# Value copies moved from the Vector engine to the Scalar engine, the first-layer bias moved to GpSimd, and the Vector and Scalar loops reordered

A Trainium2 kernel in raw Bass, reviewed for correctness before it was run.

## The reference

~~~python
import numpy as np
import jax
import jax.numpy as jnp
def _softmax(x, axis=-1):
    return jax.nn.softmax(x, axis=axis)
def _gelu(x):
    return jax.nn.gelu(x, approximate=True)
def _silu(x):
    return jax.nn.silu(x)
def _sigmoid(x):
    return jax.nn.sigmoid(x)
def _layernorm(x, axis=-1, eps=1e-05):
    m = jnp.mean(x, axis=axis, keepdims=True)
    v = jnp.var(x, axis=axis, keepdims=True)
    return (x - m) / jnp.sqrt(v + eps)
def _scatter_add(tgt, idx, src, axis=0):
    return tgt.at[idx].add(src)
def _segment_sum(src, seg, n):
    return jax.ops.segment_sum(src, seg, n)
kernel_name = 'mk_prb_d1_jaxref_r8_33e034'
def setup_inputs(seed: int=0):
    np.random.seed(seed)
    _w = jnp.asarray
    def _L0_attn_setup():
        import jax, jax.numpy as jnp
        import numpy as np
        B, N, DIM = (2, 256, 128)
        HEADS, DHEAD = (16, 64)
        GNN_DEPTH = 2
        EPS = 1e-05
        def layer_norm(x, gamma):
            mu = jnp.mean(x, axis=-1, keepdims=True)
            var = jnp.var(x, axis=-1, keepdims=True)
            return (x - mu) / jnp.sqrt(var + EPS) * gamma
        key = jax.random.key(seed)
        ks = jax.random.split(key, 12)
        hd = HEADS * DHEAD
        s = lambda fan: 1.0 / np.sqrt(fan)
        return {'x': jax.random.normal(ks[0], (B, N, DIM), dtype=jnp.float32), 'gamma_in': jnp.ones((DIM,), dtype=jnp.float32), 'Wq': jax.random.normal(ks[1], (DIM, hd), dtype=jnp.float32) * s(DIM), 'Wk': jax.random.normal(ks[2], (DIM, hd), dtype=jnp.float32) * s(DIM), 'Wv': jax.random.normal(ks[3], (DIM, hd), dtype=jnp.float32) * s(DIM), 'gnn_w': jax.random.normal(ks[4], (GNN_DEPTH, DHEAD, DHEAD), dtype=jnp.float32) * s(DHEAD), 'gnn_b': jnp.zeros((GNN_DEPTH, DHEAD), dtype=jnp.float32), 'lin_w': jax.random.normal(ks[5], (DHEAD, DHEAD), dtype=jnp.float32) * s(DHEAD), 'lin_b': jnp.zeros((DHEAD,), dtype=jnp.float32), 'Wo': jax.random.normal(ks[6], (hd, DIM), dtype=jnp.float32) * s(hd), 'gamma_out': jnp.ones((DIM,), dtype=jnp.float32)}
    _L0_attn_in = _L0_attn_setup()
    def _L0_ffn_setup():
        import jax, jax.numpy as jnp
        import numpy as np
        D_MODEL, FF_DIM = (128, 256)
        N_SHARED, N_ROUTED, TOP_K = (1, 8, 2)
        BATCH, SEQ = (2, 256)
        key = jax.random.key(seed)
        ks = jax.random.split(key, 8)
        init = lambda k, shape: jax.random.normal(k, shape, jnp.float32) * 0.02
        x = jax.random.normal(ks[0], (BATCH, SEQ, D_MODEL), jnp.float32)
        Wg = init(ks[1], (D_MODEL, N_ROUTED))
        Ws1 = init(ks[2], (D_MODEL, FF_DIM))
        Ws3 = init(ks[3], (D_MODEL, FF_DIM))
        Ws2 = init(ks[4], (FF_DIM, D_MODEL))
        We1 = init(ks[5], (N_ROUTED, D_MODEL, FF_DIM))
        We3 = init(ks[6], (N_ROUTED, D_MODEL, FF_DIM))
        We2 = init(ks[7], (N_ROUTED, FF_DIM, D_MODEL))
        return {'x': x, 'Wg': Wg, 'Ws1': Ws1, 'Ws3': Ws3, 'Ws2': Ws2, 'We1': We1, 'We3': We3, 'We2': We2}
    _L0_ffn_in = _L0_ffn_setup()
    _d = {'L0_attn_x': _L0_attn_in['x'], 'L0_attn_gamma_in': _L0_attn_in['gamma_in'], 'L0_attn_Wq': _L0_attn_in['Wq'], 'L0_attn_Wk': _L0_attn_in['Wk'], 'L0_attn_Wv': _L0_attn_in['Wv'], 'L0_attn_gnn_w': _L0_attn_in['gnn_w'], 'L0_attn_gnn_b': _L0_attn_in['gnn_b'], 'L0_attn_lin_w': _L0_attn_in['lin_w'], 'L0_attn_lin_b': _L0_attn_in['lin_b'], 'L0_attn_Wo': _L0_attn_in['Wo'], 'L0_attn_gamma_out': _L0_attn_in['gamma_out'], 'L0_ffn_Wg': _L0_ffn_in['Wg'], 'L0_ffn_Ws1': _L0_ffn_in['Ws1'], 'L0_ffn_Ws3': _L0_ffn_in['Ws3'], 'L0_ffn_Ws2': _L0_ffn_in['Ws2'], 'L0_ffn_We1': _L0_ffn_in['We1'], 'L0_ffn_We3': _L0_ffn_in['We3'], 'L0_ffn_We2': _L0_ffn_in['We2']}
    _x0 = _d['L0_attn_x']
    _d['L0_attn_x'] = jax.random.normal(jax.random.fold_in(jax.random.key(seed), 1), (8, 256, 128), dtype=_x0.dtype)
    del _x0
    return _d
def reference(L0_attn_x, L0_attn_gamma_in, L0_attn_Wq, L0_attn_Wk, L0_attn_Wv, L0_attn_gnn_w, L0_attn_gnn_b, L0_attn_lin_w, L0_attn_lin_b, L0_attn_Wo, L0_attn_gamma_out, L0_ffn_Wg, L0_ffn_Ws1, L0_ffn_Ws3, L0_ffn_Ws2, L0_ffn_We1, L0_ffn_We3, L0_ffn_We2):
    def _L0_attn_ref(x, gamma_in, Wq, Wk, Wv, gnn_w, gnn_b, lin_w, lin_b, Wo, gamma_out):
        import jax, jax.numpy as jnp
        import numpy as np
        B, N, DIM = (2, 256, 128)
        HEADS, DHEAD = (16, 64)
        GNN_DEPTH = 2
        EPS = 1e-05
        def layer_norm(x, gamma):
            mu = jnp.mean(x, axis=-1, keepdims=True)
            var = jnp.var(x, axis=-1, keepdims=True)
            return (x - mu) / jnp.sqrt(var + EPS) * gamma
        b, n, _ = x.shape
        scale = DHEAD ** (-0.5)
        xn = layer_norm(x, gamma_in)
        q = (xn @ Wq).reshape(b, n, HEADS, DHEAD).transpose(0, 2, 1, 3) * scale
        k = (xn @ Wk).reshape(b, n, HEADS, DHEAD).transpose(0, 2, 1, 3)
        v = (xn @ Wv).reshape(b, n, HEADS, DHEAD).transpose(0, 2, 1, 3)
        sim = jnp.einsum('bhid,bhjd->bhij', q, k)
        mask_value = -jnp.finfo(sim.dtype).max
        causal_mask = jnp.triu(jnp.ones((n, n), dtype=bool), k=1)
        sim = jnp.where(causal_mask, mask_value, sim)
        attn = jax.nn.softmax(sim.astype(jnp.float32), axis=-1)
        out = jnp.einsum('bhij,bhjd->bhid', attn, v)
        adj = attn.reshape(b * HEADS, n, n)
        adj = jnp.clip(adj + jnp.eye(n, dtype=adj.dtype), 0.0, 1.0)
        deg = jnp.sum(adj, axis=-1, keepdims=True)
        feats = v.reshape(b * HEADS, n, DHEAD)
        for l in range(GNN_DEPTH):
            h = feats @ gnn_w[l] + gnn_b[l]
            h = jnp.einsum('bij,bjd->bid', adj, h) / deg
            feats = jax.nn.gelu(h + feats, approximate=False)
        gnn_out = feats @ lin_w + lin_b
        out = out + gnn_out.reshape(b, HEADS, n, DHEAD)
        out = out.transpose(0, 2, 1, 3).reshape(b, n, HEADS * DHEAD)
        return layer_norm(out @ Wo, gamma_out)
    def _L0_ffn_ref(x, Wg, Ws1, Ws3, Ws2, We1, We3, We2):
        import jax, jax.numpy as jnp
        import numpy as np
        D_MODEL, FF_DIM = (128, 256)
        N_SHARED, N_ROUTED, TOP_K = (1, 8, 2)
        BATCH, SEQ = (2, 256)
        B, S, d = x.shape
        E = Wg.shape[1]
        xf = x.reshape(-1, d)
        T = xf.shape[0]
        gates = jax.nn.sigmoid(xf @ Wg)
        vals, idx = jax.lax.top_k(gates, TOP_K)
        vals = vals / vals.sum(axis=-1, keepdims=True)
        w = jnp.zeros((T, E), x.dtype).at[jnp.arange(T)[:, None], idx].add(vals)
        shared = jax.nn.silu(xf @ Ws1) * (xf @ Ws3) @ Ws2
        h = jax.nn.silu(jnp.einsum('td,edf->tef', xf, We1)) * jnp.einsum('td,edf->tef', xf, We3)
        routed = jnp.einsum('tef,efd,te->td', h, We2, w)
        out = (shared + routed) / (N_SHARED + TOP_K)
        return out.reshape(B, S, d)
    x = L0_attn_x
    xn = _layernorm(x, axis=-1)
    x = x + _L0_attn_ref(xn, L0_attn_gamma_in, L0_attn_Wq, L0_attn_Wk, L0_attn_Wv, L0_attn_gnn_w, L0_attn_gnn_b, L0_attn_lin_w, L0_attn_lin_b, L0_attn_Wo, L0_attn_gamma_out) + _L0_ffn_ref(xn, L0_ffn_Wg, L0_ffn_Ws1, L0_ffn_Ws3, L0_ffn_Ws2, L0_ffn_We1, L0_ffn_We3, L0_ffn_We2)
    return x
_drawn_inputs = setup_inputs
def setup_inputs(seed=0):
    import zlib
    import numpy as np
    out = dict(_drawn_inputs(seed))
    spreads = {'L0_attn_gamma_in': (1.0, 0.2),
     'L0_attn_gnn_b': (0.0, 0.1),
     'L0_attn_lin_b': (0.0, 0.1),
     'L0_attn_gamma_out': (1.0, 0.2)}
    factors = {'L0_ffn_Wg': 8.0,
     'L0_ffn_Ws1': 8.0,
     'L0_ffn_Ws3': 8.0,
     'L0_ffn_Ws2': 8.0,
     'L0_ffn_We1': 8.0,
     'L0_ffn_We3': 8.0,
     'L0_ffn_We2': 8.0}
    for name, (base, spread) in spreads.items():
        noise = np.random.default_rng([zlib.crc32(name.encode()), seed]).standard_normal(out[name].shape)
        drawn = base * np.exp(spread * noise) if base else spread * noise
        out[name] = jnp.asarray(drawn.astype(out[name].dtype))
    for name, factor in factors.items():
        out[name] = (out[name] * factor).astype(out[name].dtype)
    return out
~~~

## The kernel before

This version passed the check below.

Parts that the change does not touch are left out, as marked.

~~~python
from contextlib import ExitStack
import concourse.bass as bass
from concourse import mybir
from concourse.alu_op_type import AluOpType as ALU
F32 = mybir.dt.float32
F32R = mybir.dt.float32r
U32 = mybir.dt.uint32
ACT = mybir.ActivationFunctionType
AX_X = mybir.AxisListType.X
P = 128
T = 2
H, DH = 16, 64
PAIRS = H // 2
E = 9
C = 2
VHW = 2 * DH + 2
BANKS = 8
STACKS = 2
EPS = 1e-5
MASKED = -3.0e38
def product_jobs():
    jobs = []
# ... lines 23 to 40 left out
    jobs += two("layer2", 1) + up(8) + [("x_turn", 0), ("down", 7)] + two("weigh2", 1)
    stack = lambda p: ("stack", p)
    part = lambda p: ("out", p)
    jobs += [("gates", 1), ("qm", PAIRS), stack(0), ("qm", PAIRS + 1), stack(1), ("down", 8), stack(2), part(0), part(1)]
    jobs += [stack(3), part(2), stack(4), part(3), stack(5), part(4), stack(6), part(5), stack(7)]
    jobs += [("scores", H), part(6), ("scores", H + 1), part(7), ("out_turn", 0)]
    return jobs
ORDER = product_jobs()
JOBS = [job for job in ORDER if job[0] != "out" or job[1] == 0]
SLOTS = -(-len(JOBS) // BANKS) * BANKS
READ_BY = {
    "gates": "gates_taken", "qm": "qm_split", "vh": "vh_copied", "scores": "scores_masked",
    "turn": "et_copied", "layer1": "layer1_copied", "gate_up": "silu_made", "up": "hidden_made",
    "down": "down_added", "layer2": "z_copied", "weigh2": "weigh2_scaled", "stack": "stack_split",
    "x_turn": "xt_split", "out": "y_copied", "out_turn": "y_normed",
}
AHEAD = {"gates": 1, "gates_taken": 1, "qm": 2, "qm_copied": 2, "qm_split": 2, "scores": 2, "out_turn": 1}
VECTOR_LINKS = 30
PER_SEQ = {
    "gates": 1, "qm": PAIRS, "vh": PAIRS, "scores": H, "turn": H, "layer1": H, "gate_up": E, "up": E,
    "down": E, "layer2": 4, "weigh2": 4, "stack": PAIRS, "x_turn": 1, "out": PAIRS, "out_turn": 1,
    "gates_taken": 1, "ez_done": 1, "qm_copied": PAIRS, "exp_done": 2 * H, "et_copied": H, "layer1_copied": H,
    "tanh_done": E, "gelu1_done": 2, "z_copied": 4, "gelu2_done": 2, "stack_copied": PAIRS,
    "xt_copied": 1, "y_copied": 1,
    "vh_copied": PAIRS, "scores_masked": H, "negmax_done": PAIRS, "diag_set": PAIRS, "silu_made": E,
    "hidden_made": E, "down_added": E, "norms_done": 2, "layer1_sum": 2,
    "weigh2_scaled": 4, "y_normed": 1, "var_eps": 3, "xa_done": 1, "chain": VECTOR_LINKS, "qm_split": PAIRS,
    "stack_split": PAIRS, "xt_split": 1, "x_taken": 1,
    "values_out": 2, "f1_biased": 2, "layer2_sum": 2, "rstd_done": 3, "result_done": 1,
    "pool_chain": 3,
    "result_left": 1,
}
def build(nc, x, gamma_in, Wq, Wk, Wv, gnn_w, gnn_b, lin_w, lin_b, Wo, gamma_out,
          Wg, Ws1, Ws3, Ws2, We1, We3, We2, out):
    B = x.shape[0]
    DM = x.shape[2]
    F = C * P
    FE = E * F
    assert x.shape[1] == T * P and DM == P
    with ExitStack() as ctx:
        def sb(name, shape, dt=F32):
            return ctx.enter_context(nc.sbuf_tensor(name, shape, dt))
# ... lines 83 to 86 left out
        sem = {n: ctx.enter_context(nc.semaphore(n)) for n in PER_SEQ}
        once = {n: ctx.enter_context(nc.semaphore(n)) for n in (
            "ld_x0", "x_loaded", "ld_q", "ld_v", "ld_g", "ld_o", "ld_e", "ld_raw", "pool_setup", "setup_product",
            "act_setup", "dve_setup", "vh_w_split", "ffn_w_split", "o_w_split", "pool_link",
            "counters_set", "stored", "first_var_eps", "first_rstd", "first_xa", "dve_chain")}
# ... lines 92 to 97 left out
        psum = ctx.enter_context(nc.psum_tensor("psum", [P, BANKS, 512], F32))
# ... lines 99 to 101 left out
                i += PER_SEQ[kind]
            return psum[:, slot[kind, i] % BANKS, :]
        ident = sb("ident", [P, P])
        mask1 = sb("mask1", [P, 2 * P])
        mask0 = mask1[:, P:2 * P]
        rank = sb("rank", [P, 8])
        minus_half = sb("minus_half", [P, T])
        gamma_col = sb("gamma_col", [P, 1])
        gamma_out_row = sb("gamma_out_row", [P, P])
        b1_row = sb("b1_row", [P, 2 * DH])
        b2_row = sb("b2_row", [P, DH])
        lin_b_col = sb("lin_b_col", [DH, 1])
        w2_2 = sb("w2_2", [P, P])
        m_w = halves("m_w", [P, H, P])
        vh_w = halves("vh_w", [P, H, 2 * DH])
        o_w = halves("o_w", [P, H, P])
        out_bias = sb("out_bias", [P, 1])
        wg = halves("wg", [P, 8])
        w_gate = halves("w_gate", [P, E, F])
        w_up = halves("w_up", [P, E, F])
        w_down = sb("w_down", [P, E, C, P])
        x_in = sb("x_in", [P, T, P])
        xn = sb("xn", [P, T, P])
        xa_t0 = sb("xa_t0", [P, P])
        xa_t = halves("xa_t", [P, T * P])
        xn_t = halves("xn_t", [P, T * P])
        stats = sb("stats", [P, T, 6])
        mv = sb("mv", [P, T, 2])
        var_eps = sb("var_eps", [P, T])
        rstd = sb("rstd", [P, T])
        qm0 = sb("qm0", [P, 2, 2, P])
        qm1 = halves("qm1", [P, 2, 2, P])
        vh = sb("vh", [P, T, H, VHW])
        work = sb("work", [P, PAIRS * T * P])
        ex = work[:, 0:4 * 3 * P].rearrange("p (h k j) -> p h k j", h=4, k=3)
        mx = sb("mx", [P, H, T])
        negmax = sb("negmax", [P, H, T])
        D = sb("D", [P, H, T])
# ... lines 140 to 177 left out
        block = ctx.enter_context(nc.Block())
        def bc(ap, n):
            return ap.unsqueeze(len(ap.shape)).to_broadcast(list(ap.shape) + [n])
        def heads_t(ap):
            return ap.rearrange("p h t -> p t h")
        LOADS = dict(ld_x0=1, ld_q=2, ld_v=7, ld_g=3, ld_o=3, ld_e=3, ld_raw=4)
        def loaded(eng, name):
            eng.wait_ge(once[name], 16 * LOADS[name])
        @block.sync
        def _(sp):
            sp.dma_start(x_in[:], x_dram[0]).then_inc(once["ld_x0"], 16)
            sp.dma_start(wq, Wq).then_inc(once["ld_q"], 16)
            sp.dma_start(wv, Wv).then_inc(once["ld_v"], 16)
            sp.wait_ge(once["pool_setup"], 3)
            for n in range(2):
                for k, w in ((0, w1_2), (1, w2_2)):
                    sp.dma_start(w[n * DH:(n + 1) * DH, n * DH:(n + 1) * DH], gnn_w[k]).then_inc(once["ld_v"], 16)
            sp.dma_start(b1_row[:, DH:2 * DH], gnn_b[0].partition_broadcast(P)).then_inc(once["ld_v"], 16)
            sp.dma_start(s_raw[:, 0, :], Ws1).then_inc(once["ld_raw"], 16)
            sp.dma_start(s_raw[:, 1, :], Ws3).then_inc(once["ld_raw"], 16)
            sp.dma_start(u_raw, We3.rearrange("e d f -> d e f")).then_inc(once["ld_raw"], 16)
            sp.dma_start(w_down[:, 0], Ws2.rearrange("(c p) d -> p c d", p=P)).then_inc(once["ld_e"], 16)
            sp.dma_start(w_down[:, 1:5], We2[0:4].rearrange("e (c p) d -> p e c d", p=P)).then_inc(once["ld_e"], 16)
            sp.dma_start(w_down[:, 5:9], We2[4:8].rearrange("e (c p) d -> p e c d", p=P)).then_inc(once["ld_e"], 16)
            for n in sem:
                sp.sem_inc(sem[n], 1)
            sp.sem_inc(once["counters_set"], 1)
            with sp.Fori(0, B) as b:
                need(sp, b, "result_done", 1)
                sp.dma_start(out_dram[(b + B - 1) % B], yn).then_inc(once["stored"], 16)
                sp.wait_ge(once["stored"], b * 16 + 16)
                sp.sem_inc(sem["result_left"], 1)
                need(sp, b, "x_taken", 1)
                sp.dma_start(x_in[:], x_dram[(b + 1) % B]).then_inc(once["x_loaded"], 16)
            need(sp, B, "result_done", 1)
            sp.dma_start(out_dram[B - 1], yn).then_inc(once["stored"], 16)
            sp.wait_ge(once["stored"], 16 * (B + 1))
            sp.wait_ge(once["x_loaded"], 16 * B)
        SETUP = (["x_turn"] + ["w_turn"] * 6 + ["m"] * 4 + ["vw1"] * 2 + ["lin_turn"] + ["lin_wo"] * 4 + ["bias"])
        first = {k: SETUP.index(k) for k in SETUP}
# ... lines 218 to 243 left out
        def turned_by_act(src):
            nc.scalar.activation(xa_t[0][:], src[:, 0:T * P], ACT.Copy, scale=gamma_col[:, 0:1])
            return nc.scalar.copy(xn_t[0][:], src[:, T * P:2 * T * P])
        def turned_by_dve(src):
            nc.vector.scalar_tensor_tensor(out=xa_t[1][:], in0=src[:, 0:T * P], scalar=gamma_col[:, 0:1],
                                           in1=plain(xa_t[0][:]), op0=ALU.mult, op1=ALU.subtract)
            nc.vector.tensor_tensor(xn_t[1][:], src[:, T * P:2 * T * P], plain(xn_t[0][:]), ALU.subtract)
            return nc.vector.tensor_scalar(xa_t0[:], src[:, 0:P], gamma_col[:, 0:1], None, ALU.mult)
        @block.gpsimd
        def _(pool):
            pool.memset(w1_2, 0.0).then_inc(once["pool_setup"], 1)
            pool.memset(w2_2[:], 0.0).then_inc(once["pool_setup"], 1)
            pool.memset(b1_row[:], 0.0).then_inc(once["pool_setup"], 1)
            pool.memset(minus_half[:], -0.5)
            pool.memset(ffn[:], 0.0)
            pool.memset(mask1[:], 0.0)
            pool.memset(vh[:, :, :, 2 * DH:VHW], 1.0)
            pool.memset(ones, 1.0).then_inc(once["pool_setup"], 1)
            pool.iota(rank[:], pattern=[[-1, 8]], base=8, channel_multiplier=0,
                      allow_small_or_imprecise_dtypes=True)
            pool.wait_ge(once["pool_setup"], 4)
            pool.affine_select(out=ident[:], in_=ones, compare_op=ALU.is_equal, fill=0.0, base=0,
                               pattern=[[-1, P]], channel_multiplier=1)
            pool.affine_select(out=mask1[:, P:2 * P], in_=mask1[:, P:2 * P], compare_op=ALU.is_ge,
                               fill=MASKED, base=0, pattern=[[-1, P]],
                               channel_multiplier=1).then_inc(once["pool_setup"], 1)
            for n in range(2):
                pool.wait_ge(once["first_var_eps"], n + 1)
                pool.tensor_tensor(rstd[:], var_eps[:], minus_half[:], ALU.pow).then_inc(once["first_rstd"], 1)
            split_count = [0]
            def split(pair, raw, signal):
# ... lines 275 to 279 left out
                if signal:
                    ins.then_inc(once[signal], 1)
            loaded(pool, "ld_v")
            split([w[:] for w in wg], wg_raw, None)
            split([w[:, :, 0:DH] for w in vh_w], wv.rearrange("p (h d) -> p h d", h=H), "vh_w_split")
# ... lines 285 to 292 left out
            def rstd_of(b, n):
                need(pool, b, "var_eps", n + 1)
                pool.tensor_tensor(rstd[:], var_eps[:], minus_half[:], ALU.pow).then_inc(sem["rstd_done"], 1)
            pool.wait_ge(once["counters_set"], 1)
            def finish(b):
                rstd_of(b, 0)
                need(pool, b, "down_added", 0)
                need(pool, b, "y_normed", 1)
                pool.tensor_tensor(yn, yn, gamma_out_row[:].unsqueeze(1).to_broadcast([P, T, P]),
                                   ALU.mult).then_inc(sem["pool_chain"], 1)
                need(pool, b, "pool_chain", 1)
                pool.tensor_tensor(yn, yn, ffn[:], ALU.add).then_inc(sem["result_done"], 1)
            with pool.Fori(0, B) as b:
                finish(b)
                rstd_of(b, 1)
                rstd_of(b, 2)
                for hf in range(2):
                    hs = slice(hf * PAIRS, (hf + 1) * PAIRS)
                    need(pool, b, "norms_done", hf + 1)
                    pool.tensor_tensor(vo[:, :, hs], vh[:, :, hs, 0:DH], bc(heads_t(kV[:, hs]), DH), ALU.mult)
                    values = of[:, hs, :, 0:DH].rearrange("p h t d -> p t h d")
                    pool.tensor_tensor(values, values,
                                       bc(heads_t(rD[:, hs]), DH), ALU.mult).then_inc(sem["pool_chain"], 1)
                    need(pool, b, "pool_chain", hf + 2)
                    pool.tensor_tensor(values, values, vo[:, :, hs], ALU.add).then_inc(sem["values_out"], 1)
                for hf in range(2):
                    hs = slice(hf * PAIRS, (hf + 1) * PAIRS)
                    need(pool, b, "layer2", 2 * hf + 2)
                    pool.tensor_tensor(f1[:, :, hs, :], f1[:, :, hs, :],
                                       b2_row[:].unsqueeze(1).unsqueeze(1).to_broadcast([P, T, PAIRS, DH]),
                                       ALU.add).then_inc(sem["f1_biased"], 1)
                for hf in range(2):
                    hs = slice(hf * PAIRS, (hf + 1) * PAIRS)
                    need(pool, b, "weigh2_scaled", 2 * hf + 2)
                    need(pool, b, "f1_biased", hf + 1)
                    pool.tensor_tensor(h2[:, :, hs, :], h2[:, :, hs, :], f1[:, :, hs, :],
                                       ALU.add).then_inc(sem["layer2_sum"], 1)
            finish(B)
        @block.scalar
        def _(act):
# ... lines 333 to 336 left out
            act.dma_start(lin_b_col[:], lin_b.rearrange("(p o) -> p o", o=1)).then_inc(once["ld_o"], 16)
            act.dma_start(b2_row[:], gnn_b[1].partition_broadcast(P)).then_inc(once["ld_g"], 16)
            act.dma_start(gamma_out_row[:], gamma_out.partition_broadcast(P)).then_inc(once["ld_g"], 16)
            act.dma_start(wg_raw, Wg).then_inc(once["ld_v"], 16)
            act.dma_start(g_raw, We1.rearrange("e d f -> d e f")).then_inc(once["ld_raw"], 16)
            loaded(act, "ld_g")
            for n in range(len(SETUP)):
                if by_act(n):
# ... lines 345 to 350 left out
                    ins.then_inc(once["act_setup"], 1)
            def read(b, kind, n):
                need(act, b, kind, n + 1)
                return bank(kind, 0 if kind == "out" else n)
            def copy_qm(b, p):
                need(act, b, "qm", p + 1)
                src = bank("qm", p).rearrange("p (a n) -> p a n", a=2)
                if b is not None:
                    need(act, b, "scores", 2 * p - 2)
                nc.scalar.copy(qm0[:, p % 2], src[:, :, 0:P])
                nc.scalar.copy(qm1[0][:, p % 2], src[:, :, P:2 * P]).then_inc(sem["qm_copied"], 1)
            def take_gates(src):
                nc.scalar.copy(z_exp[:], src[:, 0:T * 8].rearrange("p (t e) -> p t e", t=T)
                               ).then_inc(sem["gates_taken"], 1)
            def exp_gates(b):
                need(act, b, "gates_taken", 1)
                nc.scalar.activation(ez[:], z_exp[:], ACT.Exp, scale=-1.0).then_inc(sem["ez_done"], 1)
            def exps(b, h):
                need(act, b, "negmax_done", h // 2 + 1)
                for t in range(T):
                    blocks = slice(0, 1) if t == 0 else slice(1, 3)
                    e = ex[:, h % 4, blocks, :].rearrange("p k j -> p (k j)")
                    nc.scalar.activation(e, e, ACT.Exp, bias=negmax[:, h, t:t + 1], scale=1.0,
                                         accum_out=D[:, h, t:t + 1]).then_inc(sem["exp_done"], 1)
            def copy_et(b, h):
                src = read(b, "turn", h)
                nc.scalar.copy(et[:, h, :], src[:, 0:3 * P]).then_inc(sem["et_copied"], 1)
            def copy_l1(b, h):
                src = read(b, "layer1", h)
                if h == 0:
                    act.wait_ge(once["o_w_split"], 1)
                nc.scalar.copy(l1[:, h, :, :], src[:, 0:T * VHW].rearrange("p (t d) -> p t d", t=T)
                               ).then_inc(sem["layer1_copied"], 1)
            def tanh(b, e):
                src = read(b, "gate_up", e)
                need(act, b, "down", max(e - 1, 0))
                nc.scalar.activation(hid[:, e % 2, :], src, ACT.Tanh, scale=0.5).then_inc(sem["tanh_done"], 1)
            def gelu1(b, hf):
                hs = slice(hf * PAIRS, (hf + 1) * PAIRS)
                need(act, b, "layer1_sum", hf + 1)
                nc.scalar.activation(f1[:, :, hs, :], h1[:, :, hs, :], ACT.Gelu).then_inc(sem["gelu1_done"], 1)
            def gelu2(b, hf):
                hs = slice(hf * PAIRS, (hf + 1) * PAIRS)
                need(act, b, "layer2_sum", hf + 1)
                nc.scalar.activation(of[:, hs, :, DH:2 * DH].rearrange("p h t d -> p t h d"), h2[:, :, hs, :],
                                     ACT.Gelu).then_inc(sem["gelu2_done"], 1)
            def copy_z(b, g):
                src = read(b, "layer2", g)
                nc.scalar.copy(zt[:, 2 * g:2 * g + 2, :].rearrange("p q n -> p (q n)"), src
                               ).then_inc(sem["z_copied"], 1)
            def copy_stack(b, p):
                src = read(b, "stack", p)
                if p >= STACKS:
                    need(act, b, "out", p - STACKS + 1)
                nc.scalar.copy(of_t[0][:, p % STACKS, :], src).then_inc(sem["stack_copied"], 1)
            act.wait_ge(once["counters_set"], 1)
            need(act, None, "gates", 2)
            take_gates(bank("gates", 1))
            copy_qm(None, PAIRS)
            copy_qm(None, PAIRS + 1)
            with act.Fori(0, B) as b:
                need(act, b, "norms_done", 0)
                need(act, b, "values_out", 0)
                exps(b, 0)
                exps(b, 1)
                exp_gates(b)
                for s in range(PAIRS):
                    if s >= 1:
                        copy_et(b, 2 * s - 2)
                        copy_et(b, 2 * s - 1)
                    if s + 1 < PAIRS:
                        exps(b, 2 * s + 2)
                        exps(b, 2 * s + 3)
                    if s + 2 < PAIRS:
                        copy_qm(b, s + 2)
                    if s >= 2:
                        tanh(b, s - 2)
                    if s >= 1:
                        copy_l1(b, 2 * s - 2)
                        copy_l1(b, 2 * s - 1)
                copy_et(b, H - 2)
                copy_et(b, H - 1)
                tanh(b, 6)
                gelu1(b, 0)
                copy_l1(b, H - 2)
                copy_l1(b, H - 1)
                copy_z(b, 0)
# ... lines 438 to 442 left out
                tanh(b, 8)
                turned_by_act(read(b, "x_turn", 0)).then_inc(sem["xt_copied"], 1)
                gelu2(b, 0)
                take_gates(read(b, "gates", 1))
                copy_qm(b, PAIRS)
                copy_stack(b, 0)
                copy_qm(b, PAIRS + 1)
                copy_stack(b, 1)
                gelu2(b, 1)
# ... lines 452 to 457 left out
        def _(dve):
            V = nc.vector
            carried = [0]
            def carry_wait():
                carried[0] += 1
                return V.memset(carrier[:, carried[0] - 1:carried[0]], 0.0)
            def mean_var(n, src, link):
                for t in range(T):
                    ins = V.bn_stats(stats[:, t, :], src(t))
# ... lines 467 to 470 left out
                link(ins)
                return V.tensor_scalar(var_eps[:], mv[:, :, 1], EPS, None, ALU.add)
            def normed(dst, src):
                for t in range(T):
                    ins = V.tensor_scalar(dst(t), src(t), mv[:, t, 0:1], rstd[:, t:t + 1], ALU.subtract, ALU.mult)
                return ins
            links = [0]
# ... lines 478 to 481 left out
            loaded(dve, "ld_x0")
            mean_var(0, lambda t: x_in[:, t, :], link_once).then_inc(once["first_var_eps"], 1)
            dve.wait_ge(once["first_rstd"], 1)
            link_once(normed(lambda t: xn[:, t, :], lambda t: x_in[:, t, :]))
            mean_var(1, lambda t: xn[:, t, :], link_once).then_inc(once["first_var_eps"], 1)
            dve.wait_ge(once["first_rstd"], 2)
            normed(lambda t: xa[:, t, :], lambda t: xn[:, t, :]).then_inc(once["first_xa"], 1)
            loaded(dve, "ld_g")
            loaded(dve, "ld_v")
            dve.wait_ge(once["pool_setup"], 5)
            for n in range(len(SETUP)):
                if by_dve(n):
                    dve.wait_ge(once["setup_product"], n + 1)
                    if by_act(n):
                        emptied_by_act = sum(map(by_act, range(n + 1)))
                        dve.wait_ge(once["act_setup"], emptied_by_act)
                    if SETUP[n] == "x_turn":
                        ins = turned_by_dve(psum[:, n % BANKS, :])
                    else:
                        for hi, lo, src, scale in setup_targets(n):
                            if lo is None:
                                ins = V.tensor_copy(hi, src)
                            else:
                                ins = V.scalar_tensor_tensor(out=lo, in0=src, scalar=scale, in1=plain(hi),
                                                             op0=ALU.mult, op1=ALU.subtract)
                    ins.then_inc(once["dve_setup"], 1)
            def read(b, kind, n):
                need(dve, b, kind, n + 1)
                return bank(kind, n)
            def mask_scores(b, p):
                for h in (2 * p, 2 * p + 1):
                    src = read(b, "scores", h)
                    need(dve, b, "turn", max(h - 3, 0))
                    carry_wait()
                    V.tensor_tensor_reduce(ex[:, h % 4, 0, :], src[:, 0:P], mask0, 1.0, MASKED,
                                           ALU.add, ALU.max, mx[:, h, 0:1])
                    V.tensor_tensor_reduce(ex[:, h % 4, 1:3, :].rearrange("p k j -> p (k j)"), src[:, P:3 * P], mask1[:], 1.0, MASKED,
                                           ALU.add, ALU.max, mx[:, h, 1:2]).then_inc(sem["scores_masked"], 1)
                need(dve, b, "scores_masked", 2 * p + 2)
                V.tensor_scalar(negmax[:, 2 * p:2 * p + 2, :], mx[:, 2 * p:2 * p + 2, :], -1.0, None,
                                ALU.mult).then_inc(sem["negmax_done"], 1)
            def split_qm(b, p):
                need(dve, b, "qm_copied", p + 1)
                src = bank("qm", p).rearrange("p (a n) -> p a n", a=2)
                V.tensor_tensor(qm1[1][:, p % 2], src[:, :, P:2 * P], plain(qm1[0][:, p % 2]),
                                ALU.subtract).then_inc(sem["qm_split"], 1)
            def split_stack(b, p):
                need(dve, b, "stack_copied", p + 1)
                V.tensor_tensor(of_t[1][:, p % STACKS, :], bank("stack", p), plain(of_t[0][:, p % STACKS, :]),
                                ALU.subtract).then_inc(sem["stack_split"], 1)
            def copy_vh(b, n):
                q, t = n // 2, n % 2
                need(dve, b, "values_out", 0)
                src = read(b, "vh", n)
                V.tensor_tensor(vh[:, t, 4 * q:4 * q + 4, 0:2 * DH], src.rearrange("p (h d) -> p h d", h=4),
                                b1_row[:].unsqueeze(1).to_broadcast([P, 4, 2 * DH]),
                                ALU.add).then_inc(sem["vh_copied"], 1)
            def set_diagonal(b, p):
                need(dve, b, "exp_done", 4 * p + 4)
                carry_wait()
                r = 2 * (p % 2)
                V.copy_predicated(ex[:, r:r + 2, 0:3:2, :],
                                  ident[:].bitcast(U32).unsqueeze(1).unsqueeze(1).to_broadcast([P, 2, 2, P]),
                                  bc(D[:, 2 * p:2 * p + 2, :], P)).then_inc(sem["diag_set"], 1)
            def norms(b, hf, link):
                hs = slice(hf * PAIRS, (hf + 1) * PAIRS)
                need(dve, b, "layer1_copied", PAIRS * (hf + 1))
                V.reciprocal(rG[:, hs], l1[:, hs, :, 2 * DH])
                link(V.reciprocal(rD[:, hs], D[:, hs]))
                link(V.tensor_tensor(kV[:, hs], l1[:, hs, :, 2 * DH], rD[:, hs], ALU.mult))
                V.tensor_scalar(kV[:, hs], kV[:, hs], -1.0, 1.0, ALU.mult, ALU.add).then_inc(sem["norms_done"], 1)
            def scale_layer1(b, hf, link):
                hs = slice(hf * PAIRS, (hf + 1) * PAIRS)
                if hf == 0:
                    need(dve, b, "gelu2_done", 0)
                link(V.tensor_tensor(h1[:, :, hs, :], l1[:, hs, :, DH:2 * DH].rearrange("p h t d -> p t h d"),
                                     bc(heads_t(rG[:, hs]), DH), ALU.mult))
                V.tensor_tensor(h1[:, :, hs, :], h1[:, :, hs, :], vh[:, :, hs, 0:DH],
                                ALU.add).then_inc(sem["layer1_sum"], 1)
            def choose(b, part, link):
                need(dve, b, "ez_done", 1)
                g, m, s1, o1, g2, s2, o2 = (gw[:, i] for i in range(7))
                v1, v2, p1, p2, den, rden = (gv[:, i] for i in range(6))
                ranks = rank[:].unsqueeze(1).to_broadcast([P, T, 8])
                if part == 0:
                    link(V.tensor_scalar(g, ez[:], 1.0, None, ALU.add))
                    link(V.reciprocal(gates[:], g))
                    link(V.tensor_reduce(v1, gates[:], AX_X, ALU.max))
                    link(V.tensor_tensor(m, gates[:], bc(v1, 8), ALU.is_equal))
                    link(V.tensor_tensor(s1, m, ranks, ALU.mult))
                    link(V.tensor_reduce(p1, s1, AX_X, ALU.max))
                    link(V.tensor_tensor(o1, s1, bc(p1, 8), ALU.is_equal))
                elif part == 1:
                    link(V.scalar_tensor_tensor(out=g2, in0=o1, scalar=-4.0, in1=gates[:], op0=ALU.mult, op1=ALU.add))
                    link(V.tensor_reduce(v2, g2, AX_X, ALU.max))
                    link(V.tensor_tensor(m, g2, bc(v2, 8), ALU.is_equal))
                    link(V.tensor_tensor(s2, m, ranks, ALU.mult))
                    link(V.tensor_reduce(p2, s2, AX_X, ALU.max))
                    link(V.tensor_tensor(o2, s2, bc(p2, 8), ALU.is_equal))
                else:
                    V.tensor_tensor(den, v1, v2, ALU.add)
                    link(V.tensor_tensor(m, o1, o2, ALU.add))
                    V.reciprocal(rden, den)
# ... lines 585 to 587 left out
            def hidden(b, e):
                g = bank("gate_up", e)
                need(dve, b, "tanh_done", e + 1)
                V.scalar_tensor_tensor(out=hid[:, e % 2, :], in0=hid[:, e % 2, :], scalar=1.0, in1=g,
                                       op0=ALU.add, op1=ALU.mult).then_inc(sem["silu_made"], 1)
                u = read(b, "up", e)
                need(dve, b, "silu_made", e + 1)
                V.tensor_tensor(hid[:, e % 2, :], hid[:, e % 2, :], u, ALU.mult).then_inc(sem["hidden_made"], 1)
            def add_down(b, e):
                src = read(b, "down", e)
                if e == 0:
                    need(dve, b, "result_done", 1)
                    V.scalar_tensor_tensor(out=ffn[:], in0=src[:, 0:T * P].rearrange("p (t d) -> p t d", t=T),
                                           scalar=0.5 / 3.0, in1=x_in[:], op0=ALU.mult,
                                           op1=ALU.add).then_inc(sem["down_added"], 1)
                    need(dve, b, "down_added", 1)
                    carry_wait().then_inc(sem["x_taken"], 1)
# ... lines 605 to 611 left out
            def scale_weigh2(b, n):
# ... lines 613 to 615 left out
                V.tensor_tensor(h2[:, t, hs, :], src.rearrange("p (h d) -> p h d", h=PAIRS),
                                bc(rG[:, hs, t], DH), ALU.mult).then_inc(sem["weigh2_scaled"], 1)
            dve.wait_ge(once["counters_set"], 1)
            split_qm(None, PAIRS)
# ... lines 620 to 628 left out
            def finish_stats(b, link):
                need(dve, b, "out_turn", 1)
                mean_var(2, lambda t: y[:, t * P:(t + 1) * P], link).then_inc(sem["var_eps"], 1)
            def finish_norm(b):
                need(dve, b, "result_left", 0)
                need(dve, b, "rstd_done", 1)
                normed(lambda t: yn[:, t, :], lambda t: y[:, t * P:(t + 1) * P]).then_inc(sem["y_normed"], 1)
            with dve.Fori(0, B) as b:
                link = linker(b)
                mask_scores(b, 0)
                finish_stats(b, link)
                set_diagonal(b, 0)
                for s in range(PAIRS):
                    if s + 1 < PAIRS:
                        mask_scores(b, s + 1)
                    if s == 0:
                        finish_norm(b)
                    copy_vh(b, s)
                    if s + 2 < PAIRS:
                        split_qm(b, s + 2)
                    if s >= 2:
                        hidden(b, s - 2)
                    if s + 1 < PAIRS:
                        set_diagonal(b, s + 1)
                    if s >= 3:
                        add_down(b, s - 3)
                    if s < 3:
                        choose(b, s, link)
                    if s == 4:
                        dve.wait_ge(once["x_loaded"], b * 16 + 16)
                        mean_var(0, lambda t: x_in[:, t, :], link).then_inc(sem["var_eps"], 1)
                    if s == 5:
                        need(dve, b, "rstd_done", 2)
                        link(normed(lambda t: xn[:, t, :], lambda t: x_in[:, t, :]))
                        mean_var(1, lambda t: xn[:, t, :], link).then_inc(sem["var_eps"], 1)
                        norms(b, 0, link)
                    if s == 6:
                        need(dve, b, "rstd_done", 3)
                        normed(lambda t: xa[:, t, :], lambda t: xn[:, t, :]).then_inc(sem["xa_done"], 1)
                        scale_layer1(b, 0, link)
                hidden(b, 6)
                norms(b, 1, link)
                scale_layer1(b, 1, link)
                add_down(b, 5)
                hidden(b, 7)
                scale_weigh2(b, 0)
                scale_weigh2(b, 1)
                add_down(b, 6)
                hidden(b, 8)
                add_down(b, 7)
                need(dve, b, "xt_copied", 1)
                turned_by_dve(bank("x_turn", 0)).then_inc(sem["xt_split"], 1)
# ... lines 681 to 685 left out
                split_stack(b, 1)
                add_down(b, 8)
                for p in range(2, 8):
                    split_stack(b, p)
                assert count[0] == VECTOR_LINKS, count[0]
                count[0] = 0
            finish_stats(B, linker(B))
            finish_norm(B)
        @block.tensor
        def _(pe):
            def setup_bank(n):
                if n >= BANKS:
                    emptied(pe, n - BANKS)
                return psum[:, n % BANKS, :]
            pe.wait_ge(once["pool_setup"], 5)
            pe.wait_ge(once["first_xa"], 1)
            for n, kind in enumerate(SETUP):
                k = n - first[kind]
                dst = setup_bank(n)
                if kind == "x_turn":
                    for j, src in enumerate((xa, xn)):
                        for t in range(T):
                            ins = pe.transpose(dst[:, (2 * j + t) * P:(2 * j + t + 1) * P], src[:, t, :], ident[:])
                elif kind == "w_turn":
                    if k == 0:
                        loaded(pe, "ld_q")
                    if k == 4:
                        loaded(pe, "ld_v")
                    w = (wq, wk, wv)[k // 2]
                    for j in range(4):
# ... lines 716 to 860 left out
_INS = ["x", "gamma_in", "Wq", "Wk", "Wv", "gnn_w", "gnn_b", "lin_w", "lin_b", "Wo", "gamma_out"]
_FFN = ["Wg", "Ws1", "Ws3", "Ws2", "We1", "We3", "We2"]
def kernel(**inputs):
# ... lines 864 to 868 left out
    for name in ["L0_attn_" + n for n in _INS] + ["L0_ffn_" + n for n in _FFN]:
        a = np.ascontiguousarray(inputs[name])
        arrays[f"in_{name}"] = a
        args.append(nc.dram_tensor(f"in_{name}", a.shape, mybir.dt.from_np(a.dtype), kind="ExternalInput").ap())
    out = nc.dram_tensor("out", inputs["L0_attn_x"].shape, F32, kind="ExternalOutput").ap()
# ... lines 874 to 877 left out
~~~

## The change

The change takes load off the Vector engine by letting the Scalar engine copy each `vh` product out of PSUM with no bias added. Because each adjacency row divided by its degree sums to one, the first GNN bias need not pass through the weighting. GpSimd therefore writes `v + b1` into `h1` ahead of time, and the Vector engine adds the weighed product to it. The Vector and Scalar loops are rotated so that score masking, exponentials and PSUM evacuations start earlier.

~~~diff
--- before.py
+++ after.py
@@ -58,16 +58,17 @@
 VECTOR_LINKS = 30
 PER_SEQ = {
     "gates": 1, "qm": PAIRS, "vh": PAIRS, "scores": H, "turn": H, "layer1": H, "gate_up": E, "up": E,
     "down": E, "layer2": 4, "weigh2": 4, "stack": PAIRS, "x_turn": 1, "out": PAIRS, "out_turn": 1,
+    "vh_copied": PAIRS,
     "gates_taken": 1, "ez_done": 1, "qm_copied": PAIRS, "exp_done": 2 * H, "et_copied": H, "layer1_copied": H,
     "tanh_done": E, "gelu1_done": 2, "z_copied": 4, "gelu2_done": 2, "stack_copied": PAIRS,
     "xt_copied": 1, "y_copied": 1,
-    "vh_copied": PAIRS, "scores_masked": H, "negmax_done": PAIRS, "diag_set": PAIRS, "silu_made": E,
+    "scores_masked": H, "negmax_done": PAIRS, "diag_set": PAIRS, "silu_made": E,
     "hidden_made": E, "down_added": E, "norms_done": 2, "layer1_sum": 2,
     "weigh2_scaled": 4, "y_normed": 1, "var_eps": 3, "xa_done": 1, "chain": VECTOR_LINKS, "qm_split": PAIRS,
     "stack_split": PAIRS, "xt_split": 1, "x_taken": 1,
-    "values_out": 2, "f1_biased": 2, "layer2_sum": 2, "rstd_done": 3, "result_done": 1,
+    "v_biased": 2, "values_out": 2, "f1_biased": 2, "layer2_sum": 2, "rstd_done": 3, "result_done": 1,
     "pool_chain": 3,
     "result_left": 1,
 }
 def build(nc, x, gamma_in, Wq, Wk, Wv, gnn_w, gnn_b, lin_w, lin_b, Wo, gamma_out,
@@ -107,9 +108,9 @@
         rank = sb("rank", [P, 8])
         minus_half = sb("minus_half", [P, T])
         gamma_col = sb("gamma_col", [P, 1])
         gamma_out_row = sb("gamma_out_row", [P, P])
-        b1_row = sb("b1_row", [P, 2 * DH])
+        b1_row = sb("b1_row", [P, DH])
         b2_row = sb("b2_row", [P, DH])
         lin_b_col = sb("lin_b_col", [DH, 1])
         w2_2 = sb("w2_2", [P, P])
         m_w = halves("m_w", [P, H, P])
@@ -187,13 +188,13 @@
         def _(sp):
             sp.dma_start(x_in[:], x_dram[0]).then_inc(once["ld_x0"], 16)
             sp.dma_start(wq, Wq).then_inc(once["ld_q"], 16)
             sp.dma_start(wv, Wv).then_inc(once["ld_v"], 16)
-            sp.wait_ge(once["pool_setup"], 3)
+            sp.wait_ge(once["pool_setup"], 2)
             for n in range(2):
                 for k, w in ((0, w1_2), (1, w2_2)):
                     sp.dma_start(w[n * DH:(n + 1) * DH, n * DH:(n + 1) * DH], gnn_w[k]).then_inc(once["ld_v"], 16)
-            sp.dma_start(b1_row[:, DH:2 * DH], gnn_b[0].partition_broadcast(P)).then_inc(once["ld_v"], 16)
+            sp.dma_start(b1_row[:], gnn_b[0].partition_broadcast(P)).then_inc(once["ld_v"], 16)
             sp.dma_start(s_raw[:, 0, :], Ws1).then_inc(once["ld_raw"], 16)
             sp.dma_start(s_raw[:, 1, :], Ws3).then_inc(once["ld_raw"], 16)
             sp.dma_start(u_raw, We3.rearrange("e d f -> d e f")).then_inc(once["ld_raw"], 16)
             sp.dma_start(w_down[:, 0], Ws2.rearrange("(c p) d -> p c d", p=P)).then_inc(once["ld_e"], 16)
@@ -252,17 +253,16 @@
         @block.gpsimd
         def _(pool):
             pool.memset(w1_2, 0.0).then_inc(once["pool_setup"], 1)
             pool.memset(w2_2[:], 0.0).then_inc(once["pool_setup"], 1)
-            pool.memset(b1_row[:], 0.0).then_inc(once["pool_setup"], 1)
             pool.memset(minus_half[:], -0.5)
             pool.memset(ffn[:], 0.0)
             pool.memset(mask1[:], 0.0)
             pool.memset(vh[:, :, :, 2 * DH:VHW], 1.0)
             pool.memset(ones, 1.0).then_inc(once["pool_setup"], 1)
             pool.iota(rank[:], pattern=[[-1, 8]], base=8, channel_multiplier=0,
                       allow_small_or_imprecise_dtypes=True)
-            pool.wait_ge(once["pool_setup"], 4)
+            pool.wait_ge(once["pool_setup"], 3)
             pool.affine_select(out=ident[:], in_=ones, compare_op=ALU.is_equal, fill=0.0, base=0,
                                pattern=[[-1, P]], channel_multiplier=1)
             pool.affine_select(out=mask1[:, P:2 * P], in_=mask1[:, P:2 * P], compare_op=ALU.is_ge,
                                fill=MASKED, base=0, pattern=[[-1, P]],
@@ -303,10 +303,20 @@
                 need(pool, b, "pool_chain", 1)
                 pool.tensor_tensor(yn, yn, ffn[:], ALU.add).then_inc(sem["result_done"], 1)
             with pool.Fori(0, B) as b:
                 finish(b)
+                def bias_v(hf):
+                    hs = slice(hf * PAIRS, (hf + 1) * PAIRS)
+                    need(pool, b, "vh_copied", 4 * hf + 4)
+                    if hf == 0:
+                        need(pool, b, "gelu2_done", 0)
+                    pool.tensor_tensor(h1[:, :, hs, :], vh[:, :, hs, 0:DH],
+                                       b1_row[:].unsqueeze(1).unsqueeze(1).to_broadcast([P, T, PAIRS, DH]),
+                                       ALU.add).then_inc(sem["v_biased"], 1)
+                bias_v(0)
                 rstd_of(b, 1)
                 rstd_of(b, 2)
+                bias_v(1)
                 for hf in range(2):
                     hs = slice(hf * PAIRS, (hf + 1) * PAIRS)
                     need(pool, b, "norms_done", hf + 1)
                     pool.tensor_tensor(vo[:, :, hs], vh[:, :, hs, 0:DH], bc(heads_t(kV[:, hs]), DH), ALU.mult)
@@ -374,8 +384,13 @@
                                          accum_out=D[:, h, t:t + 1]).then_inc(sem["exp_done"], 1)
             def copy_et(b, h):
                 src = read(b, "turn", h)
                 nc.scalar.copy(et[:, h, :], src[:, 0:3 * P]).then_inc(sem["et_copied"], 1)
+            def copy_vh(b, n):
+                q, t = n // 2, n % 2
+                src = read(b, "vh", n)
+                nc.scalar.copy(vh[:, t, 4 * q:4 * q + 4, 0:2 * DH], src.rearrange("p (h d) -> p h d", h=4)
+                               ).then_inc(sem["vh_copied"], 1)
             def copy_l1(b, h):
                 src = read(b, "layer1", h)
                 if h == 0:
                     act.wait_ge(once["o_w_split"], 1)
@@ -417,15 +432,17 @@
                 for s in range(PAIRS):
                     if s >= 1:
                         copy_et(b, 2 * s - 2)
                         copy_et(b, 2 * s - 1)
+                    copy_vh(b, s)
+                    if s + 2 < PAIRS:
+                        copy_qm(b, s + 2)
                     if s + 1 < PAIRS:
                         exps(b, 2 * s + 2)
-                        exps(b, 2 * s + 3)
-                    if s + 2 < PAIRS:
-                        copy_qm(b, s + 2)
                     if s >= 2:
                         tanh(b, s - 2)
+                    if s + 1 < PAIRS:
+                        exps(b, 2 * s + 3)
                     if s >= 1:
                         copy_l1(b, 2 * s - 2)
                         copy_l1(b, 2 * s - 1)
                 copy_et(b, H - 2)
@@ -487,9 +504,9 @@
             dve.wait_ge(once["first_rstd"], 2)
             normed(lambda t: xa[:, t, :], lambda t: xn[:, t, :]).then_inc(once["first_xa"], 1)
             loaded(dve, "ld_g")
             loaded(dve, "ld_v")
-            dve.wait_ge(once["pool_setup"], 5)
+            dve.wait_ge(once["pool_setup"], 4)
             for n in range(len(SETUP)):
                 if by_dve(n):
                     dve.wait_ge(once["setup_product"], n + 1)
                     if by_act(n):
@@ -528,15 +545,8 @@
             def split_stack(b, p):
                 need(dve, b, "stack_copied", p + 1)
                 V.tensor_tensor(of_t[1][:, p % STACKS, :], bank("stack", p), plain(of_t[0][:, p % STACKS, :]),
                                 ALU.subtract).then_inc(sem["stack_split"], 1)
-            def copy_vh(b, n):
-                q, t = n // 2, n % 2
-                need(dve, b, "values_out", 0)
-                src = read(b, "vh", n)
-                V.tensor_tensor(vh[:, t, 4 * q:4 * q + 4, 0:2 * DH], src.rearrange("p (h d) -> p h d", h=4),
-                                b1_row[:].unsqueeze(1).to_broadcast([P, 4, 2 * DH]),
-                                ALU.add).then_inc(sem["vh_copied"], 1)
             def set_diagonal(b, p):
                 need(dve, b, "exp_done", 4 * p + 4)
                 carry_wait()
                 r = 2 * (p % 2)
@@ -551,14 +561,12 @@
                 link(V.tensor_tensor(kV[:, hs], l1[:, hs, :, 2 * DH], rD[:, hs], ALU.mult))
                 V.tensor_scalar(kV[:, hs], kV[:, hs], -1.0, 1.0, ALU.mult, ALU.add).then_inc(sem["norms_done"], 1)
             def scale_layer1(b, hf, link):
                 hs = slice(hf * PAIRS, (hf + 1) * PAIRS)
-                if hf == 0:
-                    need(dve, b, "gelu2_done", 0)
-                link(V.tensor_tensor(h1[:, :, hs, :], l1[:, hs, :, DH:2 * DH].rearrange("p h t d -> p t h d"),
-                                     bc(heads_t(rG[:, hs]), DH), ALU.mult))
-                V.tensor_tensor(h1[:, :, hs, :], h1[:, :, hs, :], vh[:, :, hs, 0:DH],
-                                ALU.add).then_inc(sem["layer1_sum"], 1)
+                weighed = l1[:, hs, :, DH:2 * DH].rearrange("p h t d -> p t h d")
+                link(V.tensor_tensor(weighed, weighed, bc(heads_t(rG[:, hs]), DH), ALU.mult))
+                need(dve, b, "v_biased", hf + 1)
+                V.tensor_tensor(h1[:, :, hs, :], weighed, h1[:, :, hs, :], ALU.add).then_inc(sem["layer1_sum"], 1)
             def choose(b, part, link):
                 need(dve, b, "ez_done", 1)
                 g, m, s1, o1, g2, s2, o2 = (gw[:, i] for i in range(7))
                 v1, v2, p1, p2, den, rden = (gv[:, i] for i in range(6))
@@ -636,37 +644,39 @@
             with dve.Fori(0, B) as b:
                 link = linker(b)
                 mask_scores(b, 0)
                 finish_stats(b, link)
-                set_diagonal(b, 0)
                 for s in range(PAIRS):
+                    if s == 1:
+                        finish_norm(b)
+                    if s >= 1:
+                        set_diagonal(b, s)
+                    if s >= 4:
+                        add_down(b, s - 4)
+                    if 1 <= s <= 3:
+                        choose(b, s - 1, link)
+                    if s == 5:
+                        dve.wait_ge(once["x_loaded"], b * 16 + 16)
+                        mean_var(0, lambda t: x_in[:, t, :], link).then_inc(sem["var_eps"], 1)
+                    if s == 6:
+                        need(dve, b, "rstd_done", 2)
+                        link(normed(lambda t: xn[:, t, :], lambda t: x_in[:, t, :]))
+                        mean_var(1, lambda t: xn[:, t, :], link).then_inc(sem["var_eps"], 1)
                     if s + 1 < PAIRS:
                         mask_scores(b, s + 1)
                     if s == 0:
-                        finish_norm(b)
-                    copy_vh(b, s)
+                        set_diagonal(b, s)
+                    if s == 6:
+                        norms(b, 0, link)
                     if s + 2 < PAIRS:
                         split_qm(b, s + 2)
                     if s >= 2:
                         hidden(b, s - 2)
-                    if s + 1 < PAIRS:
-                        set_diagonal(b, s + 1)
-                    if s >= 3:
-                        add_down(b, s - 3)
-                    if s < 3:
-                        choose(b, s, link)
-                    if s == 4:
-                        dve.wait_ge(once["x_loaded"], b * 16 + 16)
-                        mean_var(0, lambda t: x_in[:, t, :], link).then_inc(sem["var_eps"], 1)
-                    if s == 5:
-                        need(dve, b, "rstd_done", 2)
-                        link(normed(lambda t: xn[:, t, :], lambda t: x_in[:, t, :]))
-                        mean_var(1, lambda t: xn[:, t, :], link).then_inc(sem["var_eps"], 1)
-                        norms(b, 0, link)
-                    if s == 6:
+                    if s == 7:
                         need(dve, b, "rstd_done", 3)
                         normed(lambda t: xa[:, t, :], lambda t: xn[:, t, :]).then_inc(sem["xa_done"], 1)
                         scale_layer1(b, 0, link)
+                add_down(b, 4)
                 hidden(b, 6)
                 norms(b, 1, link)
                 scale_layer1(b, 1, link)
                 add_down(b, 5)
@@ -696,9 +706,9 @@
             def setup_bank(n):
                 if n >= BANKS:
                     emptied(pe, n - BANKS)
                 return psum[:, n % BANKS, :]
-            pe.wait_ge(once["pool_setup"], 5)
+            pe.wait_ge(once["pool_setup"], 4)
             pe.wait_ge(once["first_xa"], 1)
             for n, kind in enumerate(SETUP):
                 k = n - first[kind]
                 dst = setup_bank(n)
~~~

## The check

The check is the build for the chip, then a run in the instruction-level simulator with its race detector on. The run must end, and the outputs must be finite and agree with the reference within bounds. The ways it can end:

A. it passes
B. a data race: two accesses to the same memory (SBUF, PSUM or DRAM) that nothing orders, a PSUM bank conflict among them
C. a semaphore race: a wait that different increments can meet, or an increment or clear that is not ordered with a wait and can change what the wait sees
D. deadlock or hang: instructions wait on each other for ever, whether the build finds the cycle, the simulator stops, or the run times out
E. NaN or inf turns up in an output or on the way
F. wrong values: finite, but they differ from the reference by more than the check allows
G. a read of memory that was never written or still holds another tile's data, or an access out of bounds
H. the build refuses the kernel: no space, an operand or instruction that the hardware rules do not allow, or a check of the builder such as low-precision accumulation
I. the chip stops the program with an error

## The review, before the run

**Algebra.** The old `vh` carried `b1` in columns DH:2DH, and the row sum in column 2*DH divided it out again through `rG`. Now `weighed * rG` is added to `v + b1`, which gives the same value. Columns 0:DH only ever had zero added, so `vo` and the values are unchanged.

**`pool_setup`.** The increments are now `w1_2`, `w2_2`, `ones` and the mask select, four in all. The waits became 2 (sync), 3 (pool), 4 (DVE) and 4 (PE). `b1_row` has no memset left to order against its DMA. `ld_v` still totals 7 (wv, four `gnn_w`, b1, wg), and Pool runs `loaded(pool, "ld_v")` before it reads `b1_row`.

**`vh`.**
- Write after read: the old DVE wait on `values_out` is gone, but ACT has `need(act, b, "values_out", 0)` at the top of its trip. Pool's `bias_v` reads come before those value instructions in Pool order.
- Counts: eight increments per trip. `4 * hf + 4` covers `vh` jobs 0..3 for heads 0..7 and all eight for the rest.
- The ones columns are disjoint bytes, written once.

**`rD` and `kV`.** DVE no longer waits on `values_out` before `norms` overwrites them. The order survives through ACT: `values_out`, then `copy_l1`, then `layer1_copied`, then `norms`.

**`h1`.** Pool waits on `gelu2_done` 0, meaning both halves of the previous trip, then writes and raises `v_biased`. DVE waits `hf + 1` before its in-place add. `gelu1` still waits on `layer1_sum`. `h1` is now written earlier in the trip. An unseen alias would matter, but Pool has by then passed `y_normed` and the current `vh` products, so the previous trip's tail is closed.

**`l1` in place.** `weighed` touches columns DH:2DH, while Pool's values touch 0:DH. `gelu2` overwrites DH:2DH only after `layer2_sum`, which follows `layer1_sum`. The `link` orders the multiply before the add.

**Link and carrier counts.** `scale_layer1` still has one link per half. Every function is called as often as before, so 30 links and the same number of carriers remain.

**DVE order.** Written linearly, it is the old order without `copy_vh`, apart from four moves.
- `set_diagonal(0)` now follows `mask_scores(1)`.
- `finish_norm` follows `split_qm(2)`.
- `norms(0)` follows `mask_scores(7)`.
- `hidden(5)` precedes the `xa` normalisation and `scale_layer1(0)`.

The last two wait on nothing that their successors produce.

**`finish_norm` and the bank ring.** There are 111 bank jobs, so `SLOTS` is 112 and `out_turn` sits in slot 110, bank 6. The next trip's slot 6 waits on `y_normed`. That now needs scores 2 and 3, `vh` 0 and `qm` 2 first. Even with turns 0 and 1 among them, that is six jobs in slots 0..5.

**ACT order.** `copy_vh(s)` and `copy_qm(s + 2)` now precede `exps(2s + 2)`. In the old DVE order `copy_vh(s)` and `split_qm(s + 2)` preceded `set_diagonal(s + 1)`, so PE must already issue both products before turn `2s + 2`. `tanh(s - 2)` before `exps(2s + 3)` is safe likewise, since `hidden(s - 2)` preceded that diagonal.

**Pool order.** `bias_v(0)` holds back `rstd_of(b, 1)` until ACT's `copy_vh(3)`. That needs masks and diagonals from DVE trips up to `s == 2`, while DVE first waits on `rstd_done` 2 at `s == 6`. `bias_v(1)` waits only on `copy_vh(7)`, before `scale_layer1(b, 1, link)` needs it.

**Ring of `ex`.** `mask_scores(1)` writes slots 2 and 3 while `set_diagonal(0)` writes 0 and 1. `mask_scores(2)` still waits for turns 0 and 1.

**Least trusted place.** `mask_scores(b, 1)` before `set_diagonal(b, 0)` would lock up if PE issued turn 0 ahead of scores 2. Those job lines are not shown. However, pairs 0 and 1 of `qm` are made a trip ahead, so scores 2 and 3 are ready at once, whereas turn 0 waits on exponentials and the diagonal. Scores first is the natural order.

Chances: A 83%, B 5%, C 1%, D 7%, E 0.5%, F 1.5%, G 1%, H 0.5%, I 0.5%.

Forecast: A.

## The result

The version passed the check.

## Which parts matter

Each of these was run through the same check:

- the change without its part at lines 111 to 195 (from `b1_row = sb("b1_row", [P, 2 * DH])`) of the kernel before: was refused by the build ("AssertionError: Failed to broadcast [[128, 128], [1, 1], [1, 1], [1, 128]] to [128, 2, 8, 64] /   line 884, in kernel: build(nc, *args, out) /   line 253, in build: @block.gpsimd")
- the change without its part at lines 532 to 642 (from `def copy_vh(b, n):`) of the kernel before: was refused by the build ("AssertionError: 8 /   line 879, in kernel: build(nc, *args, out) /   line 474, in build: @block.vector")

## Why

The version passed. As far as it is printed, the code orders each moved access, although neither run with a part left out tests those orders.

**Bias algebra.** `rG` is the reciprocal of the row sum held in column `2 * DH`. A constant row weighted by the adjacency and divided by its sum is that constant. So `b1` may be added after the weighting, as `bias_v` does through `h1`. Columns `0:DH` of `vh` only ever had zeros added, so `vo` and the values keep their inputs.

**`vh`: written by ACT, read by Pool.** `need(pool, b, "vh_copied", 4 * hf + 4)` fits `q, t = n // 2, n % 2`. Jobs 0 to 3 fill heads 0 to 7 for both `t`, and eight jobs fill everything. A smaller count for the first half would let Pool read heads that ACT still writes (not run). Against the previous trip, ACT's `need(act, b, "values_out", 0)` was there before and now does the work of the deleted DVE wait. It also covers `rD` and `kV`: `values_out`, then ACT's `copy_l1`, then `layer1_copied`, then `norms`.

**`h1`: written by Pool, then updated by DVE.** Pool first waits for `gelu2_done` of the previous trip, and `gelu1`, which reads `h1`, comes earlier in ACT's order. DVE waits `need(dve, b, "v_biased", hf + 1)` before its in-place add. Without that wait the two engines would touch the same bytes unordered (not run). The in-place multiply on `weighed` is separated from the add by `link`.

**Place of `bias_v` in Pool's order.**
- `bias_v(0)` stands before `rstd_of(b, 1)`. It waits for ACT's `copy_vh` at ACT trip `s == 3`, which rests on diagonals up to DVE trip `s == 2`. DVE first waits for `rstd_done` 2 at `s == 6`, so this wait closes no cycle through `rstd_done`.
- `bias_v(1)` stands after `rstd_of(b, 1)` and `rstd_of(b, 2)`, and standing after the first of them matters. Suppose it stood before `rstd_of(b, 1)`. Pool would wait for ACT's `copy_vh(b, 7)` at ACT trip `s == 7`. Earlier in ACT's order, at `s == 6`, `exps(b, 14)` waits for `negmax_done` 8, which comes from `mask_scores(b, 7)`. In DVE's code that call follows `need(dve, b, "rstd_done", 2)` in trip `s == 6`. That wait would need the `rstd_of(b, 1)` held behind `bias_v(1)`: a deadlock (not run).

**Setup counts.** Four increments of `pool_setup` remain: `w1_2`, `w2_2`, `ones` and the mask select. The waits are 2, 3, 4 and 4. A wait left at 5 could never be met (not run).

**The runs with a part left out.** Both were refused by the build.
- With the old `b1_row` part kept, the row is 128 wide and `bias_v` cannot broadcast it to `[128, 2, 8, 64]`. This shows that the width must change with its reader.
- Without the part at lines 532 to 642, the build stopped with "AssertionError: 8". That part also holds the new top of DVE's loop, with `choose`, two `mean_var` calls and one linked `normed`. The number fits `assert count[0] == VECTOR_LINKS, count[0]`: four links in two `norms`, two in two `scale_layer1`, and two in `finish_stats` if `mean_var` links twice (one of those links is in left-out lines). The refusal is then about missing link calls, not about `vh` or `h1`.

**Not settled.** The product order, PE's loop, the bodies of `need` and `linker`, and the storage behind `h1`, `l1` and `of` lie in left-out lines. Only the full pass speaks for those. Both runs with a part left out also put back old waits, but the build refused them, so neither of them tests a removed wait or a changed count.

## On a chip

The pass leaves the speed open. The SBUF page of the Trainium skill says a Vector instruction with two SBUF inputs and a GpSimd instruction that reads SBUF contend, the second to issue waiting until the first finishes, and the new adds in `scale_layer1` and `bias_v` are of those kinds. Whether they overlap on a chip, and whether the move saves time, rests on nothing shown.

## The review in hindsight

The forecast of A was right. The deciding step was to write DVE's rotated loop linearly and find it to be the old order apart from `copy_vh` and four moves, then to place `bias_v(0)` against DVE's first wait for `rstd_done` 2 and `bias_v(1)` against `scale_layer1(b, 1, link)`.

The review tested the two `bias_v` calls only where they stand. For the second it said "`bias_v(1)` waits only on `copy_vh(7)`", without noting that its place after `rstd_of(b, 1)` is what avoids a cycle through `exps(b, 14)` and `mask_scores(b, 7)`.

It also treated `of` and `l1` as one storage without a reason. The printed support is that Pool multiplies `values`, a view of `of`, in place and then adds to it in place, while no other printed line writes its columns `0:DH` unless `copy_l1` does so through `l1`.

Its least trusted place, `mask_scores(b, 1)` ahead of `set_diagonal(b, 0)`, depended on product order in left-out lines, and it gave that a deadlock chance without claiming a fault.

## What to carry to other kernels

When work moves from one engine to another, list every wait that went with it and find, for each buffer it protected, the chain of semaphores that now does so. Change the shape of a constant together with its new reader: here the old width was refused by the build. An assertion on the number of linked steps caught a half-applied reorder at build time, but such a refusal says nothing about whether the waits are right.
